# A change to a kernel

A Trainium2 kernel in raw Bass. Each change is traced through the code before it is run; then its result is given, and at the end why.

## The inputs

From the reference program:

~~~python
kernel_name = 'mk_gnn_ffn_d1_gnn_r32_0327f9'
~~~

The reference program's inputs, by name, type and shape:

~~~text
x: float32 [3125, 256]
src: int32 [53125]
dst: int32 [53125]
L0_gnn_W1: float32 [256, 512]
L0_gnn_b1: float32 [512]
L0_gnn_g1: float32 [512]
L0_gnn_bt1: float32 [512]
L0_gnn_W2: float32 [512, 256]
L0_gnn_b2: float32 [256]
L0_gnn_g2: float32 [256]
L0_gnn_bt2: float32 [256]
L0_gnn_eps_gin: float32 []
L0_ffn_Wr: float32 [256, 8]
L0_ffn_br: float32 [8]
L0_ffn_ln_g: float32 [8, 256]
L0_ffn_ln_b: float32 [8, 256]
L0_ffn_W1: float32 [8, 256, 1024]
L0_ffn_b1: float32 [8, 1024]
L0_ffn_W2: float32 [8, 1024, 256]
L0_ffn_b2: float32 [8, 256]
~~~

## The kernel

This version passes the check below. Parts that the changes do not touch are left out, as marked.

~~~python
from contextlib import ExitStack
import numpy as np
import concourse.bass as bass
from concourse import mybir
F32 = mybir.dt.float32
F16 = mybir.dt.float16
I32 = mybir.dt.int32
U32 = mybir.dt.uint32
ALU = mybir.AluOpType
ACT = mybir.ActivationFunctionType
AX = mybir.AxisListType
N, D, E = 3125, 256, 53125
P = 125
C = N // P
G, S = 5, 5
XG = 4
HID = 2 * D
X, H = 8, 1024
EPS = 1e-5
BW, BJ = 16, 8
NB = C * BJ
HB = NB // 2
U = 3
WIN = U * P
PITCH = 25
NWIN = (E - WIN) // PITCH + 1
EROW = E // P
SEG = EROW // PITCH
KEY = BW * C
WSCALE = 64.0
MAGIC = 12582912.0
PIECES = [(500 * i, min(500, N - 500 * i)) for i in range(7)]
T = 128
CAP = -(-(N + T) // T) * T
NT = -(-2 * N // T) + X
TAB = NT + 3
SPARE = TAB - (-(-2 * N // T))
ROW = D + 1
V_B1, V_LNG, V_LNB = 0, X * 8, X * 8 + 2 * X
V_GB1 = V_LNB + 2 * X
V_GG1, V_GBT1, V_GB2, V_GG2, V_GBT2 = V_GB1 + 4, V_GB1 + 8, V_GB1 + 12, V_GB1 + 14, V_GB1 + 16
NV = V_GB1 + 18
PARTS = 4 * X
EARLY, AFTER_SUM, AFTER_CONV = 8, 10, 20
def width(j):
    return min(BW, P - BW * j)
class Steps:
    def __init__(self, sem):
        self.sem, self.n = sem, 0
    def inc(self, ins):
        ins.then_inc(self.sem, 1)
        self.n += 1
        return self.n
def build(nc, x, src, dst, gW1, gb1, gg1, gbt1, gW2, gb2, gg2, gbt2, eps_gin, Wr, br, ln_g, ln_b,
          W1, b1, W2, b2, out):
    ctx = ExitStack()
    with ctx:
        base = (nc.sbuf_base + 31) // 32 * 32
        top = nc.sbuf_usable_end - 128
        ctx.enter_context(nc.sbuf_tensor("arena", [128, top - base], mybir.dt.uint8))
        at = {"now": base}
        def place(name, shape, dt, offset=None):
            size = int(np.prod(shape[1:])) * mybir.dt.size(dt)
            if offset is None:
                offset = at["now"]
                at["now"] = offset + (size + 31) // 32 * 32
            assert offset + size <= top, (name, offset + size - top)
            return nc.alloc_sbuf_tensor_at(name, shape, dt, offset=offset)
        def sem(name):
            return ctx.enter_context(nc.semaphore(name))
        bank = [ctx.enter_context(nc.psum_tensor(f"bank{i}", [128, 512], F32)) for i in range(8)]
        ident = place("ident", [128, 128], F32)
# ... lines 73 to 140 left out
        WSZ = 4 * 2048 * 2
# ... lines 142 to 165 left out
        gW1_sb = place("gW1_sb", [128, 2, HID], F32, o)
        assert wbase + 3 * WSZ + 4 * N * 4 <= o and o + 4096 <= zT_at
        zT = place("zT", [128, 2, N], F32, zT_at)
        cT = zT
# ... lines 170 to 186 left out
        gW2_sb = place("gW2_sb", [128, 4, D], F32, wbase + 2 * WSZ + 8192)
        assert o + 19520 <= zT_at
        o = work
        xs = [place(f"xs{i}", [T, ROW], F32, o + 1056 * i) for i in range(4)]
# ... lines 191 to 202 left out
        window_rows = nc.dram_tensor("window_rows", [NWIN, 2 * WIN], I32).ap()
        h_table = nc.dram_tensor("h_table", [N, D], F32).ap()
        sorted_rows = nc.dram_tensor("sorted_rows", [X * CAP + SPARE * T, ROW], F32).ap()
        results = nc.dram_tensor("results", [2 * N + T, D], F32).ap()
# ... lines 207 to 282 left out
        hi_made = sem("weight_hi_made")
        weights_ready = sem("weights_ready")
        xs_in = [sem(f"xs_in{i}") for i in range(4)]
        xs_turned = sem("xs_turned")
        xe_ready = sem("xe_ready")
        xhi_ready = sem("xe_hi_ready")
        xp_ready = sem("xe_parts_ready")
        hid_summed = sem("hidden_summed")
        act_ready = sem("gelu_ready")
        ahi_ready = sem("gelu_hi_ready")
        ap_ready = sem("gelu_parts_ready")
        y_summed = sem("results_summed")
        ys_ready = sem("results_ready")
        scattered = sem("results_scattered")
        res_in = [sem(f"results_in{i}") for i in range(G)]
# ... lines 298 to 300 left out
        def load_rows(eng, to, of, done):
            eng.dma_start(to[0:112], of[0:112]).then_inc(done, 16)
            eng.dma_start(to[112:P], of[112:P]).then_inc(done, 16)
        def part_of(q):
            e, k = divmod(q, 4)
            if k < 2:
                return W1[e, 128 * k:128 * k + 128, :]
            return W2[e, 512 * (k - 2):512 * (k - 1), :].rearrange("(b p) d -> p b d", p=128)
        def stage_of(q):
            s = stage[q % 3][:, :]
            return s if q % 4 < 2 else s.rearrange("p (b d) -> p b d", d=D)
        def w_at(q, lo):
            e, k = divmod(q, 4)
            o = e * 8192 + (k // 2 * 2 + lo) * 2048 + k % 2 * 1024
            return wts[:, o:o + 1024]
        @block.sync
        def _(sp):
# ... lines 318 to 335 left out
            sp.dma_start(b2_all[:, :, :], bass.AP(b2.tensor, 0, [[0, 128], [D, X], [1, D]])).then_inc(late_in, 16)
            def load_part(q):
                if q >= 3:
                    sp.wait_ge(weights_ready, q - 2)
                sp.dma_start(stage_of(q), part_of(q)).then_inc(stage_in[q % 3], 16)
            for q in range(3):
                load_part(q)
            sp.wait_ge(flag_ready, 1)
            verdict = sp.value_load(flag[0:1, 0:1], min_val=0, max_val=1 << 20)
            with sp.If(verdict == 0):
                sp.nop()
            with sp.Else():
                sp.wait_ge(h_ready, C)
                load_rows(sp, src_nat[:, :], src.rearrange("(p t) -> p t", p=P), fb_in)
                h_t = h_table.rearrange("(c p) d -> p c d", p=P)
                sp.dma_start(h_t[:, :, :], h32[:, :, :]).then_inc(fb_in, 16)
            for q in range(3, EARLY + 3):
                load_part(q)
            sp.wait_ge(pads_ready, 2)
            for k in range(SPARE):
                r = X * CAP + T * k
                sp.dma_start(sorted_rows[r:r + T, :], pad_row[:, :]).then_inc(pads_out, 16)
            sp.wait_ge(zT_ready, C)
            sp.dma_start(gW2_sb[:, :, :], gW2.rearrange("(k p) n -> p k n", p=128)).then_inc(gW2_in, 16)
            def load_again(g):
                o = S * (g % XG)
                load_rows(sp, xagain[:, o:o + S, :], x_t[:, S * g:S * g + S, :], xagain_in)
            for g in range(XG):
                load_again(g)
            for q in range(EARLY + 3, AFTER_CONV + 3):
                load_part(q)
            sp.wait_ge(x2_ready, S)
            load_again(XG)
            sp.wait_ge(table_ready, 3)
            for e in range(X):
                r = sp.value_load(pad_at[0:1, e:e + 1], min_val=0, max_val=X * CAP - T)
                sp.dma_start(sorted_rows[bass.ds(r, T), :], pad_row[:, :]).then_inc(pads_out, 16)
            sp.wait_ge(rows_out, 16 * 2 * C)
            sp.wait_ge(pads_out, 16 * (X + SPARE))
            def load_tile(i, b):
                r = sp.value_load(tile_row[0:1, bass.ds(i, 1)], min_val=0, max_val=X * CAP + (SPARE - 1) * T)
                sp.dma_start(xs[b][:, :], sorted_rows[bass.ds(r, T), :]).then_inc(xs_in[b], 16)
            for i in range(4):
                load_tile(i, i)
            for i in range(12):
                if i + AFTER_CONV + 3 < PARTS:
                    load_part(i + AFTER_CONV + 3)
                sp.wait_ge(scattered, 16 * (i + 1))
                load_tile(i + 4, i % 4)
            with sp.Fori(0, (NT - 1 - 12) // 4) as it:
                for k in range(4):
                    i = it * 4 + (12 + k)
                    sp.wait_ge(scattered, i * 16 + 16)
                    load_tile(i + 4, k)
            sp.wait_ge(scattered, 16 * NT)
            for k in range(4):
                sp.wait_ge(xs_in[k], 16 * (TAB // 4))
            r_t = results[0:2 * N, :].rearrange("(k c p) d -> p k c d", p=P, k=2)
            for g in range(G):
                for k in range(2):
                    load_rows(sp, res[:, k, S * g:S * g + S, :], r_t[:, k, S * g:S * g + S, :], res_in[g])
            o_t = out.rearrange("(c p) d -> p c d", p=P)
            for g in range(G):
                sp.wait_ge(mixed, 2 * S * (g + 1))
                load_rows(sp, o_t[:, S * g:S * g + S, :], x2[:, S * g:S * g + S, :], stored)
            sp.wait_ge(stored, 32 * G)
        @block.gpsimd
        def _(pool):
            g = nc.gpsimd
            g.memset(wait_src[:, :], 0.0).then_inc(made, 1)
            g.memset(ident[:, :], 0.0).then_inc(made, 1)
            g.memset(ones16[:, :], 1.0).then_inc(made, 1)
            g.memset(ones[:, :], 1.0).then_inc(made, 1)
            g.memset(before16[:, :], 1.0).then_inc(made, 1)
            g.memset(upto[:, :], 1.0).then_inc(made, 1)
            g.iota(node0[:, :], pattern=[[P, C + 1], [BW, BJ]], base=0, channel_multiplier=0,
                   allow_small_or_imprecise_dtypes=True).then_inc(made, 1)
            g.iota(key_iota[:, :], pattern=[[1, KEY]], base=0, channel_multiplier=0,
                   allow_small_or_imprecise_dtypes=True).then_inc(made, 1)
            pool.wait_ge(made, 8)
            g.affine_select(out=ident[:, :], in_=ident[:, :], compare_op=ALU.not_equal, fill=1.0, base=0,
                            pattern=[[-1, 128]], channel_multiplier=1).then_inc(turned_made, 1)
            for n, edges in enumerate((dst, src)):
# ... lines 419 to 444 left out
            def carry_wait(done):
                g.tensor_tensor(after_wait[:, :], wait_src[:, :], wait_src[:, :], ALU.add).then_inc(done, 1)
            pool.wait_ge(flag_ready, 1)
            verdict = pool.value_load(flag[0:1, 0:1], min_val=0, max_val=1 << 20)
            with pool.If(verdict == 0):
                pool.nop()
            with pool.Else():
                pool.wait_ge(fb_in, 48)
                with pool.Fori(0, EROW) as t:
                    pool.wait_ge(fb_index_ready, t + 1)
                    carry_wait(fb_waited)
# ... lines 456 to 458 left out
                    pool.wait_ge(fb_waited, t + 1)
            def split(q):
                s = stage[q % 3]
                pool.wait_ge(stage_in[q % 3], 16 * (q // 3 + 1))
                g.tensor_scalar(s[:, :], s[:, :], WSCALE, 1.0, ALU.mult, ALU.mult).then_inc(w_scaled, 1)
                pool.wait_ge(w_scaled, q + 1)
                g.tensor_scalar(w_at(q, 0), s[:, :], 1.0, 1.0, ALU.mult, ALU.mult).then_inc(hi_made, 1)
                pool.wait_ge(hi_made, q + 1)
                g.tensor_tensor(w_at(q, 1), s[:, :], w_at(q, 0), ALU.subtract).then_inc(weights_ready, 1)
            for q in range(EARLY):
                split(q)
            pool.wait_ge(zT_ready, C)
            for q in range(EARLY, AFTER_SUM):
                split(q)
            pool.wait_ge(c_summed, 14)
            for q in range(AFTER_SUM, AFTER_CONV):
                split(q)
            for c in range(C):
                s = c % S
                if s == 0:
                    pool.wait_ge(rows_ready, c // S + 1)
                for k in range(2):
                    g.indirect_dma_start(out=sorted_rows, out_offset=bass.IndirectOffsetOnAxis(
                        ap=sloti[:, k, s:s + 1], axis=0), in_=rows[:, s, k, :], in_offset=None)\
                        .then_inc(rows_out, 16)
            def scatter(i, b, r):
                if not isinstance(i, int) or i:
                    pool.wait_ge(scattered, i * 16)
                    pool.wait_ge(waited, i)
                pool.wait_ge(ys_ready, i + 1)
                carry_wait(waited)
                g.indirect_dma_start(out=results, out_offset=bass.IndirectOffsetOnAxis(
                    ap=xs[r][:, D:ROW].bitcast(I32), axis=0), in_=ys[b][:, :], in_offset=None)\
                    .then_inc(scattered, 16)
            pool.wait_ge(rows_out, 16 * 2 * C)
            for i in range(13):
                if i + AFTER_CONV < PARTS:
                    split(i + AFTER_CONV)
                scatter(i, i % 2, i % 4)
            with pool.Fori(0, (NT - 13) // 4) as it:
                for k in range(4):
                    i = it * 4 + (13 + k)
                    scatter(i, (13 + k) % 2, (13 + k) % 4)
        @block.vector
        def _(v):
            d = nc.vector
            vs = Steps(vec)
            def ordered():
                v.wait_ge(vec, vs.n)
            v.wait_ge(dst_in, 48)
            vs.inc(d.memset(bad[:, :], 0.0))
            vs.inc(d.tensor_copy(dstf[:, :], dst_nat[:, :]))
            ordered()
            vs.inc(d.tensor_tensor(over[:, 0:EROW - 1], dstf[:, 0:EROW - 1], dstf[:, 1:EROW], ALU.is_gt))
            vs.inc(d.tensor_tensor(bad[0:P - 1, 1:2], dstf[0:P - 1, EROW - 1:EROW], next_dst[0:P - 1, :],
                                   ALU.is_gt))
            ordered()
            v.wait_ge(made, 8)
            vs.inc(d.tensor_reduce(bad[:, 0:1], over[:, 0:EROW - 1], AX.X, ALU.add))
            seg = dstf[:, :].rearrange("p (k s) -> p k s", s=PITCH)
            first_node = node0[:, 0:NB].unsqueeze(1).to_broadcast([P, SEG, NB])
            next_node = node0[:, 1:NB + 1].unsqueeze(1).to_broadcast([P, SEG, NB])
            vs.inc(d.tensor_tensor(last_cmp[:, :, :], first_node,
                                   seg[:, :, PITCH - 1:PITCH].to_broadcast([P, SEG, NB]), ALU.is_gt))
            d.tensor_tensor(first_cmp[:, :, :], next_node, seg[:, :, 0:1].to_broadcast([P, SEG, NB]),
                            ALU.is_gt).then_inc(cmp_ready, 1)
            v.wait_ge(starts_summed, 1)
            vs.inc(d.tensor_copy(cnt[:, :], bank[0][0:HB, 0:6]))
            ordered()
            vs.inc(d.tensor_scalar_min(startf[:, :], cnt[:, 0:2], float(NWIN - 1)))
            ordered()
            d.tensor_copy(starti[:, :], startf[:, :]).then_inc(starts_ready, 1)
            vs.inc(d.tensor_tensor(missed[:, :], cnt[:, 2:4], startf[:, :], ALU.subtract))
            ordered()
            d.tensor_scalar(missed[:, :], missed[:, :], float(WIN // PITCH), None, ALU.is_gt)\
                .then_inc(starts_ready, 1)
            def parts(n):
                sl = slice(S * n, S * n + S)
                v.wait_ge(h_ready, S * n + S)
                vs.inc(d.tensor_copy(h16[:, sl, 0:D], h32[:, sl, :]))
                ordered()
                d.tensor_tensor(h16[:, sl, D:2 * D], h32[:, sl, :], h16[:, sl, 0:D], ALU.subtract)\
                    .then_inc(parts_ready, 1)
# ... lines 542 to 561 left out
            def window_keys(i):
                v.wait_ge(win_in[i], 16)
                dcol, scol = win[i][:, 0:WIN], win[i][:, WIN:2 * WIN]
                vs.inc(d.tensor_scalar(wq[i][:, :], scol, -(P - 1) / 2.0, 1.0 / P, ALU.add, ALU.mult))
                vs.inc(d.tensor_scalar(wkey[i][:, :], dcol, cnt[:, 4 + i:5 + i], float(C), ALU.subtract, ALU.mult))
                ordered()
                vs.inc(d.tensor_scalar(wq[i][:, :], wq[i][:, :], MAGIC, MAGIC, ALU.add, ALU.subtract))
                ordered()
                vs.inc(d.scalar_tensor_tensor(out=wlow[i][:, :], in0=wq[i][:, :], scalar=-float(P), in1=scol,
                                              op0=ALU.mult, op1=ALU.add))
                d.tensor_tensor(wkey[i][:, :], wkey[i][:, :], wq[i][:, :], ALU.add).then_inc(keys_made, 1)
# ... lines 573 to 590 left out
            def chunk(c, b):
                static = isinstance(c, int)
                if not static or c >= 2:
                    v.wait_ge(onehots_ready, c * BJ - BJ)
                d.tensor_copy(kc[b][:, 0, :, :], keys[:, bass.ds(c * BJ, BJ), :]).then_inc(kc_ready, 1)
                d.tensor_copy(kc[b][:, 1, :, :], lows[:, bass.ds(c * BJ, BJ), :]).then_inc(kc_ready, 1)
                v.wait_ge(kc_ready, c * 2 + 2)
                for j in range(BJ):
                    n = C * width(j)
                    if not static or c >= 1:
                        v.wait_ge(block_summed, c * BJ + (j + 1 - BJ))
                    for u in range(U):
# ... lines 603 to 606 left out
                    last.then_inc(onehots_ready, 1)
                    if j == 4 and (not static or c >= 2):
                        z(c - 2, b)
            def z(c, b):
                v.wait_ge(sums_ready, c + 1)
                if not isinstance(c, int) or c >= 2:
                    v.wait_ge(z_turned, c - 1)
                d.scalar_tensor_tensor(out=zs[b][:, :], in0=h32[:, bass.ds(c, 1), :].rearrange("p a d -> p (a d)"),
                                       scalar=eps1[:, 0:1], in1=bank[b][0:P, 0:D], op0=ALU.mult,
                                       op1=ALU.add).then_inc(z_ready, 1)
            v.wait_ge(flag_ready, 1)
            verdict = v.value_load(flag[0:1, 0:1], min_val=0, max_val=1 << 20)
            with v.If(verdict == 0):
                ordered()
                v.wait_ge(parts_ready, G)
                for c in range(3):
                    chunk(c, c % 2)
                with v.Fori(0, (C - 3) // 2) as i:
                    chunk(i * 2 + 3, 1)
                    chunk(i * 2 + 4, 0)
                z(C - 2, 1)
                z(C - 1, 0)
            with v.Else():
                ordered()
                v.wait_ge(fb_in, 48)
                v.wait_ge(parts_ready, G)
                d.memset(agg[:, :, :], 0.0).then_inc(fb_zero, 1)
                v.wait_ge(fb_zero, 1)
                with v.Fori(0, EROW) as t:
                    d.tensor_copy(fb_index[:, :], src_nat[:, bass.ds(t, 1)]).then_inc(fb_index_ready, 1)
                    v.wait_ge(fb_gathered, t * 16 + 16)
                    d.tensor_copy(fb_dst[:, :], dstf[:, bass.ds(t, 1)]).then_inc(fb_zero, 1)
                    with v.Fori(0, C) as c:
                        v.wait_ge(fb_zero, t + 2)
                        d.tensor_tensor(fb_rel[:, :], fb_dst[:, :], node0[:, bass.ds(c * BJ, 1)], ALU.subtract)\
# ... lines 642 to 648 left out
                        v.wait_ge(fb_added, t * C + c + 1)
                with v.Fori(0, C) as c:
                    a = agg[:, bass.ds(c, 1), :].rearrange("p a d -> p (a d)")
                    hc = h32[:, bass.ds(c, 1), :].rearrange("p a d -> p (a d)")
# ... lines 653 to 681 left out
            def add_x(n):
                for s in range(S):
                    c = S * n + s
                    v.wait_ge(u_turned, c + 1)
                    d.tensor_tensor(x2[:, c, :], bank[3 + c % 2][0:P, 0:D],
                                    xagain[:, c % (XG * S), :], ALU.add)\
                        .then_inc(x2_ready, 1)
            def row_stats(n, which, of, ready):
                first = vs.n
                for s in range(S):
                    ready(s)
                    vs.inc(d.bn_stats(stats[which][:, s, :], of(s)))
                for s in range(S):
                    v.wait_ge(vec, first + s + 1)
                    vs.inc(d.bn_aggr(mv[which][:, s, :], stats[which][:, s, :]))
                ordered()
                d.tensor_scalar_add(var_eps[which][:, :], mv[which][:, :, 1], EPS).then_inc(var2_ready, 1)
            def row_scales(n, which):
                v.wait_ge(std2_ready, 2 * n + which + 1)
                vs.inc(d.reciprocal(rstd[which][:, :], std[which][:, :]))
                ordered()
                d.scalar_tensor_tensor(out=shift[which][:, :], in0=mv[which][:, :, 0], scalar=-1.0,
                                       in1=rstd[which][:, :], op0=ALU.mult, op1=ALU.mult).then_inc(norm2_ready, 1)
# ... lines 705 to 752 left out
                for k in range(2):
                    vs.inc(d.tensor_tensor(picked[:, k, :, :], slot[:, :, :], hot[:, k, :, :], ALU.mult))
                ordered()
                vs.inc(d.tensor_reduce(slotf[:, :, :], picked[:, :, :, :], AX.X, ALU.add))
                ordered()
                d.tensor_copy(sloti[:, :, :], slotf[:, :, :]).then_inc(rows_ready, 1)
            v.wait_ge(counted, 1)
            vs.inc(d.tensor_scalar(steps[:, 0:1], bank[2][0:X, 0:1], T / 2 - 0.5, 1.0 / T, ALU.add, ALU.mult))
            d.tensor_tensor(pad_at[0:1, :], bank[2][0:1, 8:8 + X], expert_row[0:1, :], ALU.add)\
                .then_inc(table_ready, 1)
            ordered()
            d.tensor_scalar(steps[:, 1:2], steps[:, 0:1], MAGIC, MAGIC, ALU.add, ALU.subtract)\
                .then_inc(tiles_ready, 1)
            v.wait_ge(tiles_ready, 1)
            vs.inc(d.tensor_scalar(steps[:, 2:3], steps[:, 1:2], -float(T), float(CAP), ALU.mult, ALU.add))
            v.wait_ge(ends_summed, 1)
            vs.inc(d.tensor_copy(steps[:, 3:4], bank[2][0:X, 16:17]))
            ordered()
            vs.inc(d.tensor_scalar(passed[:, 0, :], tile_no[:, :], steps[:, 3:4], steps[:, 2:3], ALU.is_ge, ALU.mult))
            d.tensor_scalar(passed[:, 1, :], tile_no[:, :], steps[:, 3:4], None, ALU.is_ge).then_inc(tiles_ready, 1)
            v.wait_ge(tiles_summed, 1)
            d.scalar_tensor_tensor(out=tile_row[:, :], in0=tile_no[0:1, :], scalar=float(T),
                                   in1=bank[2][0:1, 32:32 + TAB], op0=ALU.mult, op1=ALU.add).then_inc(table_ready, 1)
            d.tensor_scalar_min(tile_expert[:, :], bank[2][0:1, 128:128 + TAB], float(X - 1)).then_inc(table_ready, 1)
            v.wait_ge(mix_exp, 1)
            vs.inc(d.tensor_scalar_add(gap_sum[:, :], gap_exp[:, :], 1.0))
            ordered()
            vs.inc(d.reciprocal(mix[:, 0, :], gap_sum[:, :]))
            ordered()
            vs.inc(d.tensor_tensor(mix[:, 1, :], gap_exp[:, :], mix[:, 0, :], ALU.mult))
            v.wait_ge(table_ready, 3)
            def experts_of(i, n):
                return nc.values_load_multi_w_load_instructions(
                    tile_expert[0:1, bass.ds(i, n)], engines=[mybir.EngineType.DVE], min_val=0, max_val=X - 1)[1]
            def tile_input(i, b, e):
                v.wait_ge(xs_turned, i + 1)
                if not isinstance(i, int) or i >= 2:
                    v.wait_ge(xp_ready, i - 1)
                for k in range(2):
                    ins = d.tensor_scalar(xe[b][:, k, :], bank[6 + b][:, T * k:T * k + T],
                                          vcols[:, bass.ds(e * 2 + (V_LNG + k), 1)],
                                          vcols[:, bass.ds(e * 2 + (V_LNB + k), 1)], ALU.mult, ALU.add)
                ins.then_inc(xe_ready, 1)
                v.wait_ge(xe_ready, i + 1)
                if not isinstance(i, int) or i >= 2:
                    v.wait_ge(hid_summed, i * 2 - 2)
                d.tensor_copy(xp[b][:, 0, :, :], xe[b][:, :, :]).then_inc(xhi_ready, 1)
                v.wait_ge(xhi_ready, i + 1)
                d.tensor_tensor(xp[b][:, 1, :, :], xe[b][:, :, :], xp[b][:, 0, :, :], ALU.subtract)\
                    .then_inc(xp_ready, 1)
            def tile_act(i, b, h):
                hb = slice(4 * h, 4 * h + 4)
                v.wait_ge(act_ready, i * 2 + (h + 1))
                if not isinstance(i, int) or i >= 2:
                    v.wait_ge(y_summed, i - 1)
                d.tensor_copy(ap_[b][:, 0, hb, :], act[:, hb, :]).then_inc(ahi_ready, 1)
                v.wait_ge(ahi_ready, i * 2 + (h + 1))
                d.tensor_tensor(ap_[b][:, 1, hb, :], act[:, hb, :], ap_[b][:, 0, hb, :], ALU.subtract)\
                    .then_inc(ap_ready, 1)
            def tile_result(i, b, e):
                v.wait_ge(y_summed, i + 1)
                if not isinstance(i, int) or i >= 2:
                    v.wait_ge(scattered, i * 16 - 16)
                d.scalar_tensor_tensor(out=ys[b][:, :], in0=bank[4 + b][:, 0:D], scalar=1.0 / WSCALE,
                                       in1=b2_all[:, bass.ds(e, 1), :].rearrange("p a d -> p (a d)"),
                                       op0=ALU.mult, op1=ALU.add).then_inc(ys_ready, 1)
            def tile_step(i, b, e):
                tile_act(i, b, 1)
                tile_input(i + 2, b, e[2])
                tile_act(i + 1, 1 - b, 0)
                tile_result(i, b, e[0])
            e = experts_of(0, 6)
            tile_input(0, 0, e[0])
            tile_input(1, 1, e[1])
            tile_act(0, 0, 0)
            for k in range(4):
                tile_step(k, k % 2, e[k:k + 3])
            with v.Fori(0, (NT - 1) // 4 - 1) as it:
                e = experts_of(it * 4 + 4, 6)
                for k in range(4):
                    tile_step(it * 4 + (4 + k), k % 2, e[k:k + 3])
            tile_act(NT - 1, 0, 1)
            tile_result(NT - 1, 0, experts_of(NT - 1, 1)[0])
            for g in range(G):
                v.wait_ge(res_in[g], 64)
                for k in range(2):
                    for s in range(S):
                        c = S * g + s
                        if k:
                            v.wait_ge(mixed, 2 * S * g + s + 1)
                        d.scalar_tensor_tensor(out=x2[:, c, :], in0=res[:, k, c, :], scalar=mix[:, k, c:c + 1],
                                               in1=x2[:, c, :], op0=ALU.mult, op1=ALU.add).then_inc(mixed, 1)
        @block.scalar
        def _(a):
            s_ = nc.scalar
            for n in range(G):
                b = n % 2
                a.wait_ge(var_ready, n + 1)
                s_.activation(std[b][:, :], var_eps[b][:, :], ACT.Sqrt).then_inc(std_ready, 1)
                a.wait_ge(norm_ready, n + 1)
                for s in range(S):
                    c = S * n + s
                    s_.activation(h32[:, c, :], xraw[:, c, :], ACT.Identity, scale=rstd[b][:, s:s + 1],
                                  bias=shift[b][:, s:s + 1]).then_inc(h_ready, 1)
            def chunk(c, b):
                static = isinstance(c, int)
                for j in range(BJ):
                    a.wait_ge(block_summed, c * BJ + (j + 1))
                    if j == 0 and (not static or c >= 2):
                        a.wait_ge(sums_ready, c - 1)
                    n = width(j)
                    s_.activation(counts[b][:, :, BW * j:BW * j + n],
                                  bank[5 + j % 2][0:P, 0:C * n].rearrange("p (n h) -> p h n", h=C),
                                  ACT.Copy).then_inc(counts_ready, 1)
                    if j == 7 and (not static or c >= 2):
                        store_zT(c - 2)
            def store_zT(c):
                a.wait_ge(z_turned, c + 1)
                s_.activation(zT[:, :, bass.ds(c * P, P)], bank[2][:, 0:2 * P].rearrange("p (k n) -> p k n", k=2),
                              ACT.Copy).then_inc(zT_ready, 1)
            a.wait_ge(flag_ready, 1)
            verdict = a.value_load(flag[0:1, 0:1], min_val=0, max_val=1 << 20)
            with a.If(verdict == 0):
                for c in range(3):
                    chunk(c, c % 2)
                with a.Fori(0, (C - 3) // 2) as i:
                    chunk(i * 2 + 3, 1)
                    chunk(i * 2 + 4, 0)
                store_zT(C - 2)
                store_zT(C - 1)
            with a.Else():
                with a.Fori(0, C) as c:
                    a.wait_ge(fb_turned, c + 1)
                    s_.activation(zT[:, :, bass.ds(c * P, P)],
                                  bank[2][:, 0:2 * P].rearrange("p (k n) -> p k n", k=2),
                                  ACT.Copy).then_inc(zT_ready, 1)
            def deviation(m):
                a.wait_ge(bn_var_ready, m + 1)
                s_.activation(bn_std[:, m:m + 1], bn_var[:, m:m + 1], ACT.Sqrt).then_inc(bn_std_ready, 1)
            for m in range(4):
                for i, (c0, n) in enumerate(PIECES):
                    q = 7 * m + i
                    a.wait_ge(t_summed, q + 1)
                    s_.activation(tT[:, m, c0:c0 + n], bank[3 + q % 4][:, 0:n], ACT.Identity,
                                  bias=vcols[:, V_GB1 + m:V_GB1 + m + 1]).then_inc(t_ready, 1)
                    if i == 1 and m:
                        deviation(m - 1)
                    if i == 3 and m:
                        a.wait_ge(bn_ready, m)
                        s_.activation(tT[:, m - 1, :], tT[:, m - 1, :], ACT.Relu, scale=bn_scale[:, m - 1:m],
# ... lines 903 to 905 left out
            def store_c(i):
                c0, n = PIECES[i]
                for f in range(2):
                    r = 2 * i + f
                    a.wait_ge(c_summed, r + 1)
                    s_.activation(cT[:, f, c0:c0 + n], bank[(0, 1, 2, 7)[r % 4]][:, 0:n], ACT.Identity,
                                  bias=vcols[:, V_GB2 + f:V_GB2 + f + 1]).then_inc(c_ready, 1)
# ... lines 913 to 921 left out
            def relu_tile(c):
                b = c % 2
                if c >= 2:
                    a.wait_ge(u_turned, c - 1)
                for f in range(2):
                    ins = s_.activation(uS[b][:, f, :], cT[:, f, P * c:P * c + P], ACT.Relu,
                                        scale=bn_scale[:, 4 + f:5 + f], bias=bn_shift[:, 4 + f:5 + f])
                ins.then_inc(u_ready, 1)
# ... lines 930 to 934 left out
                if n + 1 < G:
                    for c in range(S * n + S, S * n + 2 * S):
                        relu_tile(c)
                a.wait_ge(norm2_ready, 2 * n + 1)
                for s in range(S):
                    c = S * n + s
                    if n:
                        a.wait_ge(rows_ready, n)
                        a.wait_ge(y_turned, S * n)
                    s_.activation(y[:, s, :], x2[:, c, :], ACT.Identity, scale=rstd[0][:, s:s + 1],
                                  bias=shift[0][:, s:s + 1]).then_inc(y_ready, 1)
                a.wait_ge(var2_ready, 2 * n + 2)
                s_.activation(std[1][:, :], var_eps[1][:, :], ACT.Sqrt).then_inc(std2_ready, 1)
                for s in range(S):
                    c = S * n + s
                    a.wait_ge(y_turned, c + 1)
                    s_.activation(yT[c % 2][:, :, :], bank[5 + c % 2][:, 0:2 * P].rearrange("p (k n) -> p k n", k=2),
                                  ACT.Copy).then_inc(yT_ready, 1)
            a.wait_ge(rows_ready, G)
            s_.activation(gap_exp[:, :], gap[:, :], ACT.Exp).then_inc(mix_exp, 1)
            a.wait_ge(table_ready, 3)
            def experts_of(i, n):
                return nc.values_load_multi_w_load_instructions(
                    tile_expert[0:1, bass.ds(i, n)], engines=[mybir.EngineType.Activation], min_val=0,
                    max_val=X - 1)[1]
            def gelu(i, b, e):
                for h in range(2):
                    a.wait_ge(hid_summed, i * 2 + (h + 1))
                    if not isinstance(i, int) or i >= 1:
                        a.wait_ge(ap_ready, i * 2 - 2 + (h + 1))
                    for q in range(4 * h, 4 * h + 4):
                        ins = s_.activation(act[:, q, :], bank[2 * b + h][:, T * (q % 4):T * (q % 4) + T],
                                            ACT.Gelu, scale=1.0 / WSCALE,
                                            bias=vcols[:, bass.ds(e * 8 + (V_B1 + q), 1)])
                    ins.then_inc(act_ready, 1)
            gelu(0, 0, experts_of(0, 1)[0])
            with a.Fori(0, (NT - 1) // 4) as it:
                e = experts_of(it * 4 + 1, 4)
                for k in range(4):
                    gelu(it * 4 + (k + 1), (k + 1) % 2, e[k])
        @block.tensor
        def _(pe):
            t = nc.tensor
            pe.wait_ge(made, 8)
            pe.wait_ge(turned_made, 1)
            pe.wait_ge(cmp_ready, 1)
            for i in range(2):
                hb = slice(HB * i, HB * i + HB)
                for col, of in ((i, last_cmp), (2 + i, first_cmp)):
                    for k in range(SEG):
                        t.matmul(bank[0][0:HB, col:col + 1], of[:, k, hb], ones16[0:P, 0:1],
                                 start=(k == 0), stop=(k == SEG - 1))
                last = t.matmul(bank[0][0:HB, 4 + i:5 + i], node0[0:1, hb], ones[0:1, 0:1], start=True, stop=True)
            last.then_inc(starts_summed, 1)
            pe.wait_ge(small_in, 160)
            t.transpose(bank[5][:, 0:NV], vrows[:, :], ident[0:NV, 0:NV]).then_inc(vecs_turned, 1)
            for i in range(2):
                pe.wait_ge(keys_made, i + 1)
                pe.wait_ge(vec, 1)
                for u in range(U):
                    t.transpose(bank[1 + i][0:P, HB * u:HB * u + HB], wkey[i][:, P * u:P * u + P], ident[0:HB, 0:HB])
                    last = t.transpose(bank[3 + i][0:P, HB * u:HB * u + HB], wlow[i][:, P * u:P * u + P],
                                       ident[0:HB, 0:HB])
            last.then_inc(keys_turned, 1)
            pe.wait_ge(starts_ready, 2)
            flags = ((bad[:, 0:1], P), (bad[:, 1:2], P), (missed[:, 0:1], HB), (missed[:, 1:2], HB))
            for n, (of, k) in enumerate(flags):
                last = t.matmul(bank[0][0:1, 8:9], of, ones[0:k, 0:1], start=(n == 0), stop=(n == 3))
            last.then_inc(flag_summed, 1)
            SHARE = [0, 3, 3, 4, 4, 4, 4, 3]
            def dense(c, b, k0, k1):
                for k in range(k0, k1):
                    for part in range(2):
                        last = t.matmul(bank[b][0:P, 0:D], counts[b][:, k, :], h16[:, k, D * part:D * part + D],
                                        start=(k == 0 and part == 0), stop=(k == C - 1 and part == 1))
                if k1 == C:
                    last.then_inc(sums_ready, 1)
            def turn_z(c, b):
                pe.wait_ge(z_ready, c + 1)
                if not isinstance(c, int) or c >= 1:
                    pe.wait_ge(zT_ready, c)
                for k in range(2):
                    last = t.transpose(bank[2][:, P * k:P * k + P], zs[b][:, 128 * k:128 * k + 128], ident[0:P, 0:P])
                last.then_inc(z_turned, 1)
            def chunk(c, b):
                static = isinstance(c, int)
                k0 = 0
                for j in range(BJ):
                    n = C * width(j)
                    pe.wait_ge(onehots_ready, c * BJ + (j + 1))
                    if not static or c or j >= 2:
                        pe.wait_ge(counts_ready, c * BJ + (j - 1))
                    for u in range(U):
                        last = t.matmul(bank[5 + j % 2][0:P, 0:n], low_hot[:, j, u, :], key_hot[:, j, u, 0:n],
                                        start=(u == 0), stop=(u == U - 1))
                    last.then_inc(block_summed, 1)
                    if static and c == 0:
                        continue
                    if j == 1:
                        pe.wait_ge(counts_ready, c * BJ)
                        if not static or c >= 3:
                            pe.wait_ge(z_ready, c - 2)
                    dense(c - 1, 1 - b, k0, k0 + SHARE[j])
                    k0 += SHARE[j]
                    if j == 6 and (not static or c >= 2):
                        turn_z(c - 2, b)
            pe.wait_ge(flag_ready, 1)
            verdict = pe.value_load(flag[0:1, 0:1], min_val=0, max_val=1 << 20)
            with pe.If(verdict == 0):
                pe.wait_ge(parts_ready, G)
                for c in range(3):
                    chunk(c, c % 2)
                with pe.Fori(0, (C - 3) // 2) as i:
                    chunk(i * 2 + 3, 1)
                    chunk(i * 2 + 4, 0)
# ... lines 1050 to 1053 left out
                turn_z(C - 1, 0)
            with pe.Else():
                with pe.Fori(0, EROW) as n:
                    with pe.Fori(0, C) as c:
                        pe.wait_ge(fb_hot_ready, n * C + c + 1)
                        t.matmul(bank[1][0:P, 0:D], fb_hot[:, :], gathered[:, :], start=True, stop=True)\
                            .then_inc(fb_summed, 1)
                with pe.Fori(0, C) as c:
                    pe.wait_ge(fb_z, c + 1)
                    for k in range(2):
# ... lines 1064 to 1093 left out
            def turn_u(c):
                b = c % 2
                pe.wait_ge(u_ready, c + 1)
                if c >= 2:
                    pe.wait_ge(x2_ready, c - 1)
                for k in range(2):
                    last = t.transpose(bank[3 + b][0:P, 128 * k:128 * k + 128], uS[b][:, k, :], ident[:, :])
                last.then_inc(u_turned, 1)
            for c in range(S):
                turn_u(c)
            for n in range(G):
# ... lines 1105 to 1107 left out
                def turn_y(s):
                    c = S * n + s
                    pe.wait_ge(y_ready, c + 1)
                    if c >= 2:
                        pe.wait_ge(yT_ready, c - 1)
                    for k in range(2):
                        last = t.transpose(bank[5 + c % 2][:, P * k:P * k + P], y[:, s, 128 * k:128 * k + 128],
                                           ident[0:P, 0:P])
                    last.then_inc(y_turned, 1)
                turn_y(0)
                for s in range(S):
# ... lines 1119 to 1121 left out
                    pe.wait_ge(yT_ready, c + 1)
                    if n and s == 0:
                        pe.wait_ge(both_ready, n)
                    o = bank[0][0:P, X * s:X * s + X]
# ... lines 1126 to 1139 left out
            pe.wait_ge(rows_ready, G)
            t.matmul(bank[2][0:X, 0:1], chosen[:, :], ones16[0:P, 0:1], start=True, stop=True)
            t.matmul(bank[2][0:1, 8:8 + X], ones16[0:P, 0:1], chosen[:, :], start=True, stop=True)\
                .then_inc(counted, 1)
            pe.wait_ge(tiles_ready, 1)
            t.matmul(bank[2][0:X, 16:17], upto[:, :], steps[:, 1:2], start=True, stop=True).then_inc(ends_summed, 1)
            pe.wait_ge(tiles_ready, 2)
            for k in range(2):
                last = t.matmul(bank[2][0:1, 32 + 96 * k:32 + 96 * k + TAB], ones[0:X, 0:1], passed[:, k, :],
                                start=True, stop=True)
            last.then_inc(tiles_summed, 1)
            pe.wait_ge(table_ready, 3)
            def turn_rows(r, b, laps):
                pe.wait_ge(xs_in[r], laps * 16 + 16)
                for k in range(2):
                    last = t.transpose(bank[6 + b][:, T * k:T * k + T], xs[r][:, 128 * k:128 * k + 128], ident[:, :])
                last.then_inc(xs_turned, 1)
            W_AT = 8192
            def hidden_terms(e, b, h):
                for q in range(4 * h, 4 * h + 4):
                    terms = [(wlo, xlo, k) for wlo, xlo in ((0, 0), (0, 1), (1, 0)) for k in range(2)]
                    for n, (wlo, xlo, k) in enumerate(terms):
                        yield t.matmul(bank[2 * b + h][:, T * (q % 4):T * (q % 4) + T],
                                       wts[:, bass.ds(e * W_AT + (wlo * 2048 + k * 1024 + 128 * q), 128)],
                                       xp[b][:, xlo, k, :], start=(n == 0), stop=(n == 5))
            def result_terms(e, b, h):
                for q in range(4 * h, 4 * h + 4):
                    for n, (alo, wlo) in enumerate(((0, 0), (1, 0), (0, 1))):
                        yield t.matmul(bank[4 + b][:, 0:D], ap_[b][:, alo, q, :],
                                       wts[:, bass.ds(e * W_AT + ((2 + wlo) * 2048 + D * q), D)],
                                       start=(q == 0 and n == 0), stop=(q == 7 and n == 2))
            def experts_of(i, n):
                return nc.values_load_multi_w_load_instructions(
                    tile_expert[0:1, bass.ds(i, n)], engines=[mybir.EngineType.PE], min_val=0, max_val=X - 1)[1]
            def tile_step(i, k, laps, e, e1):
                b, b1 = k % 2, (k + 1) % 2
                static = isinstance(i, int)
                pe.wait_ge(xe_ready, i + 1)
                turn_rows((k + 2) % 4, b, laps + (k + 2) // 4)
                pe.wait_ge(weights_ready, e1 * 4 + 4)
                pe.wait_ge(xp_ready, i + 2)
                if not static or i >= 2:
                    pe.wait_ge(ys_ready, i - 1)
                for h in range(2):
                    if not static or i >= 1:
                        pe.wait_ge(act_ready, i * 2 - 2 + (h + 1))
                    pe.wait_ge(ap_ready, i * 2 + (h + 1))
                    hid, res_ = hidden_terms(e1, b1, h), result_terms(e, b, h)
                    for _ in range(12):
                        next(hid)
                        last = next(hid)
                        last_result = next(res_)
                    last.then_inc(hid_summed, 1)
                last_result.then_inc(y_summed, 1)
            turn_rows(0, 0, 0)
            turn_rows(1, 1, 0)
            e = experts_of(0, 5)
            pe.wait_ge(weights_ready, e[0] * 4 + 4)
            pe.wait_ge(xp_ready, 1)
            for h in range(2):
                for last in hidden_terms(e[0], 0, h):
                    pass
                last.then_inc(hid_summed, 1)
            for k in range(4):
                tile_step(k, k, 0, e[k], e[k + 1])
            with pe.Fori(0, (NT - 1) // 4 - 1) as it:
                e = experts_of(it * 4 + 4, 5)
                for k in range(4):
                    tile_step(it * 4 + (4 + k), k, it + 1, e[k], e[k + 1])
            e = experts_of(NT - 1, 1)
            for h in range(2):
                pe.wait_ge(ap_ready, (NT - 1) * 2 + h + 1)
                for last in result_terms(e[0], 0, h):
                    pass
            last.then_inc(y_summed, 1)
_INS = ['x', 'src', 'dst', 'L0_gnn_W1', 'L0_gnn_b1', 'L0_gnn_g1', 'L0_gnn_bt1', 'L0_gnn_W2', 'L0_gnn_b2',
        'L0_gnn_g2', 'L0_gnn_bt2', 'L0_gnn_eps_gin', 'L0_ffn_Wr', 'L0_ffn_br', 'L0_ffn_ln_g', 'L0_ffn_ln_b',
        'L0_ffn_W1', 'L0_ffn_b1', 'L0_ffn_W2', 'L0_ffn_b2']
def kernel(**inputs):
    import numpy as _np
    import concourse.bacc as _bacc
    from concourse import mybir as _mybir
    from concourse.bass_utils import run_bass_kernel_spmd as _run
    nc = _bacc.Bacc("TRN2", target_bir_lowering=False, num_devices=1)
    arrays, args = {}, []
    for name in _INS:
        a = _np.ascontiguousarray(inputs[name])
        if a.ndim == 0:
            a = a.reshape(1)
        arrays[f"in_{name}_dram"] = a
        args.append(nc.dram_tensor(f"in_{name}_dram", a.shape, _mybir.dt.from_np(a.dtype), kind="ExternalInput").ap())
    args.append(nc.dram_tensor("out_0_dram", (N, D), _mybir.dt.float32, kind="ExternalOutput").ap())
    build(nc, *args)
    r = _run(nc, [arrays], core_ids=[0])
    return r.results[0]["out_0_dram"]
~~~

## The check

Each version is built for the chip and then run in the instruction-level simulator with its race detector on. The run must end, and the outputs must be finite and agree with the reference within bounds. A version can fail by a data race, a semaphore race, a deadlock, NaN or inf, wrong values, a read of memory that it has not written, or a refusal by the build. The simulator fills memory that was never written with NaN and refuses most reads of bytes that still belong to an earlier tile.

## Change 1, to the kernel above

~~~diff
--- before.py
+++ after.py
@@ -33,6 +33,8 @@
 T = 128
 CAP = -(-(N + T) // T) * T
 NT = -(-2 * N // T) + X
+LAP = 8
+assert (NT - 1) % LAP == 0 and LAP % 4 == 0
 TAB = NT + 3
 SPARE = TAB - (-(-2 * N // T))
 ROW = D + 1
@@ -786,16 +788,12 @@
                     tile_expert[0:1, bass.ds(i, n)], engines=[mybir.EngineType.DVE], min_val=0, max_val=X - 1)[1]
             def tile_input(i, b, e):
                 v.wait_ge(xs_turned, i + 1)
-                if not isinstance(i, int) or i >= 2:
-                    v.wait_ge(xp_ready, i - 1)
                 for k in range(2):
                     ins = d.tensor_scalar(xe[b][:, k, :], bank[6 + b][:, T * k:T * k + T],
                                           vcols[:, bass.ds(e * 2 + (V_LNG + k), 1)],
                                           vcols[:, bass.ds(e * 2 + (V_LNB + k), 1)], ALU.mult, ALU.add)
                 ins.then_inc(xe_ready, 1)
                 v.wait_ge(xe_ready, i + 1)
-                if not isinstance(i, int) or i >= 2:
-                    v.wait_ge(hid_summed, i * 2 - 2)
                 d.tensor_copy(xp[b][:, 0, :, :], xe[b][:, :, :]).then_inc(xhi_ready, 1)
                 v.wait_ge(xhi_ready, i + 1)
                 d.tensor_tensor(xp[b][:, 1, :, :], xe[b][:, :, :], xp[b][:, 0, :, :], ALU.subtract)\
@@ -803,8 +801,6 @@
             def tile_act(i, b, h):
                 hb = slice(4 * h, 4 * h + 4)
                 v.wait_ge(act_ready, i * 2 + (h + 1))
-                if not isinstance(i, int) or i >= 2:
-                    v.wait_ge(y_summed, i - 1)
                 d.tensor_copy(ap_[b][:, 0, hb, :], act[:, hb, :]).then_inc(ahi_ready, 1)
                 v.wait_ge(ahi_ready, i * 2 + (h + 1))
                 d.tensor_tensor(ap_[b][:, 1, hb, :], act[:, hb, :], ap_[b][:, 0, hb, :], ALU.subtract)\
@@ -821,16 +817,16 @@
                 tile_input(i + 2, b, e[2])
                 tile_act(i + 1, 1 - b, 0)
                 tile_result(i, b, e[0])
-            e = experts_of(0, 6)
+            e = experts_of(0, LAP + 2)
             tile_input(0, 0, e[0])
             tile_input(1, 1, e[1])
             tile_act(0, 0, 0)
-            for k in range(4):
+            for k in range(LAP):
                 tile_step(k, k % 2, e[k:k + 3])
-            with v.Fori(0, (NT - 1) // 4 - 1) as it:
-                e = experts_of(it * 4 + 4, 6)
-                for k in range(4):
-                    tile_step(it * 4 + (4 + k), k % 2, e[k:k + 3])
+            with v.Fori(0, (NT - 1) // LAP - 1) as it:
+                e = experts_of(it * LAP + LAP, LAP + 2)
+                for k in range(LAP):
+                    tile_step(it * LAP + (LAP + k), k % 2, e[k:k + 3])
             tile_act(NT - 1, 0, 1)
             tile_result(NT - 1, 0, experts_of(NT - 1, 1)[0])
             for g in range(G):
@@ -968,10 +964,10 @@
                                             bias=vcols[:, bass.ds(e * 8 + (V_B1 + q), 1)])
                     ins.then_inc(act_ready, 1)
             gelu(0, 0, experts_of(0, 1)[0])
-            with a.Fori(0, (NT - 1) // 4) as it:
-                e = experts_of(it * 4 + 1, 4)
-                for k in range(4):
-                    gelu(it * 4 + (k + 1), (k + 1) % 2, e[k])
+            with a.Fori(0, (NT - 1) // LAP) as it:
+                e = experts_of(it * LAP + 1, LAP)
+                for k in range(LAP):
+                    gelu(it * LAP + (k + 1), (k + 1) % 2, e[k])
         @block.tensor
         def _(pe):
             t = nc.tensor
@@ -1173,16 +1169,8 @@
                     tile_expert[0:1, bass.ds(i, n)], engines=[mybir.EngineType.PE], min_val=0, max_val=X - 1)[1]
             def tile_step(i, k, laps, e, e1):
                 b, b1 = k % 2, (k + 1) % 2
-                static = isinstance(i, int)
-                pe.wait_ge(xe_ready, i + 1)
                 turn_rows((k + 2) % 4, b, laps + (k + 2) // 4)
-                pe.wait_ge(weights_ready, e1 * 4 + 4)
-                pe.wait_ge(xp_ready, i + 2)
-                if not static or i >= 2:
-                    pe.wait_ge(ys_ready, i - 1)
                 for h in range(2):
-                    if not static or i >= 1:
-                        pe.wait_ge(act_ready, i * 2 - 2 + (h + 1))
                     pe.wait_ge(ap_ready, i * 2 + (h + 1))
                     hid, res_ = hidden_terms(e1, b1, h), result_terms(e, b, h)
                     for _ in range(12):
@@ -1193,19 +1181,21 @@
                 last_result.then_inc(y_summed, 1)
             turn_rows(0, 0, 0)
             turn_rows(1, 1, 0)
-            e = experts_of(0, 5)
+            e = experts_of(0, LAP + 1)
             pe.wait_ge(weights_ready, e[0] * 4 + 4)
             pe.wait_ge(xp_ready, 1)
             for h in range(2):
                 for last in hidden_terms(e[0], 0, h):
                     pass
                 last.then_inc(hid_summed, 1)
-            for k in range(4):
+            for k in range(LAP):
+                pe.wait_ge(weights_ready, e[k + 1] * 4 + 4)
                 tile_step(k, k, 0, e[k], e[k + 1])
-            with pe.Fori(0, (NT - 1) // 4 - 1) as it:
-                e = experts_of(it * 4 + 4, 5)
-                for k in range(4):
-                    tile_step(it * 4 + (4 + k), k, it + 1, e[k], e[k + 1])
+            pe.wait_ge(weights_ready, PARTS)
+            with pe.Fori(0, (NT - 1) // LAP - 1) as it:
+                e = experts_of(it * LAP + LAP, LAP + 1)
+                for k in range(LAP):
+                    tile_step(it * LAP + (LAP + k), k, it * (LAP // 4) + LAP // 4, e[k], e[k + 1])
             e = experts_of(NT - 1, 1)
             for h in range(2):
                 pe.wait_ge(ap_ready, (NT - 1) * 2 + h + 1)
~~~

### Trace

1. The diff, hunk by hunk.
- Constants: `LAP = 8` and an assert on `(NT - 1) % LAP`.
- `tile_input`: drops the waits on `xp_ready` (`xe[b]`) and `hid_summed` (`xp[b]`).
- `tile_act`: drops the wait on `y_summed` (`ap_[b]`).
- Vector loops: unroll 4 to 8; `experts_of` reads LAP + 2 entries.
- Scalar loop: unroll 8, LAP entries.
- PE `tile_step`: drops the waits on `xe_ready` (bank 6+b), `weights_ready` (`wts`), `xp_ready` (`xp`), `ys_ready` (bank 4+b) and `act_ready` (banks 2b1+h).
- PE driver: 8 static steps, each preceded by `weights_ready >= e[k+1]*4+4`, then one `pe.wait_ge(weights_ready, PARTS)`, then the loop with a new laps formula.

2. Constants. 2N = 6250 and ceil(6250/128) = 49, so NT = 57. NT - 1 = 56 = 7*8, so the assert holds. TAB = 60, SPARE = 11, PARTS = 32. Each engine's loop makes (56/8) - 1 = 6 trips after 8 static steps. Scalar makes 7 trips after `gelu(0)`.

3. Indices. The last vector trip (it = 5) starts at tile 48 and reads entries 48..57, inside 60. PE reads 48..56. Scalar's last trip reads 49..56. For PE laps, step i = 8it+8+k turns tile i+2, which sits in buffer (k+2)%4 at lap 2it+2+(k+2)//4. The call passes `it * (LAP // 4) + LAP // 4`, which is 2it+2, and `tile_step` adds (k+2)//4. At it = 0, k = 0 this gives tile 10, buffer 2, lap 2, wait 48. That is the third load of `xs[2]` (tiles 2, 6, 10). At the static step k = 7, tile 9 is buffer 1, lap 2. Both agree, and parity b = k%2 holds because LAP is even.

4. `xp_ready >= i-1` in `tile_input(i)`: can `xe[b]` be rewritten while tile i-2's subtract still reads it? The remaining `xs_turned >= i+1` is met by `turn_rows` in PE step i-2. Before it, PE passed step i-3's wait `ap_ready >= 2i-4`, i.e. `tile_act(i-3, 1)`. Vector issues that in its step i-3, after `tile_input(i-2)` in its step i-4. The Trainium skill describes the Vector queue as strict FIFO. The act's subtract also follows a wait on `ahi_ready`, so another Vector instruction completed in between. For i = 2, PE had waited `xp_ready >= 1` directly. Closed.

5. `hid_summed >= 2i-2`: can `xp[b]` be rewritten while hidden(i-2) reads it? Hidden(i-2) is issued in PE step i-3, or in the prologue for i = 2. The transposes for tile i come later in PE step i-2. The Trainium skill's TensorE page states that matmuls start and complete in program order, so `xs_turned >= i+1` covers it.

6. `y_summed >= i-1` in `tile_act(i, h)`: result(i-2) reads `ap_[b]`. The act waits `act_ready >= 2i+h+1`. Gelu(i,h) waited `hid_summed >= 2i+h+1`, raised in PE step i-1, after every matmul of step i-2. Same PE completion rule; closed.

7. PE `xe_ready >= i+1`: does `turn_rows` for tile i+2 overwrite bank 6+b while Vector reads tile i from it? The previous PE step waited `ap_ready >= 2i`, which is `tile_act(i-1, 1)`. Vector issues it after `tile_input(i)`, which itself contains `v.wait_ge(xe_ready, i + 1)`. At i = 0, `pe.wait_ge(xp_ready, 1)` does the work. No overlap on the bank.

8. PE `xp_ready >= i+2`: step i reads `xp[b1]` of tile i+1 after `ap_ready >= 2i+1`. Vector's order in step i-1 is act(i-1,1), input(i+1), act(i,0), result(i-1), so act(i,0) follows the subtract that fills `xp`. Its final instruction runs only after another Vector instruction (`ahi_ready`) has completed. Step 0 has input(1) before act(0,0). Ordered.

9. PE `ys_ready >= i-1`: result(i) reuses bank 4+b, which `tile_result(i-2)` reads. That read ends Vector's step i-2, ahead of act(i-1,1) and act(i,0), so `ap_ready >= 2i+1` covers it. PE `act_ready >= 2(i-1)+h+1`: `ap_ready >= 2i+h+1` rests on `act_ready >= 2i+h+1`, a later gelu of the same half. Both covered.

10. Weights: can PE read `wts` before it is filled? The static waits use `e[k+1]*4+4`, covering tiles 1..8, and the prologue covers tile 0. The loop's tiles 9..56 rest on `weights_ready >= 32`. Data is therefore safe, but when can 32 be reached? Pool is the only writer: `g.tensor_tensor(w_at(q, 1), ...).then_inc(weights_ready, 1)`, one per `split`. Splits 0..19 precede the row scatter. The other 12 come in
`for i in range(13): if i + AFTER_CONV < PARTS: split(i + AFTER_CONV); scatter(i, i % 2, i % 4)`.
So part 20+i follows `scatter(i-1)`, and each scatter contains `pool.wait_ge(ys_ready, i + 1)`.

11. Values at the PE wait. After static steps 0..7, PE has raised `y_summed` to 8 and `hid_summed` to 18 (tiles 0..8). Vector's `tile_result(7)` can run, giving `ys_ready` = 8. `tile_result(8)` needs `y_summed >= 9`, raised only by PE step 8, which is inside the Fori after the PARTS wait. Pool, trip by trip:
- i = 0: split(20) gives 21, scatter(0) needs `ys_ready` 1.
- i = 7: split(27) gives 28, scatter(7) needs 8, which is met.
- i = 8: split(28) gives 29, scatter(8) needs 9, which is never met.

Splits 29, 30 and 31 lie behind it in Pool's program order, so `weights_ready` stops at 29 and PE waits for 32.

12. Is there another way out? SP's `load_part` for q up to 31 only fills stages; `load_part(31)` sits at i = 8 and does not raise `weights_ready`. Scalar can finish gelu(8) from `hid_summed` 18. Vector can do act(8,0) after that. It then enters `tile_step(8)` and performs act(8,1); `tile_input(10)` needs `xs_turned` 11, while PE has turned tiles 0..9, so the count is 10. Vector stops there, before `tile_result(8)`. The cycle is PE (`weights_ready` 32), Pool (`ys_ready` 9), Vector (`xs_turned` 11, later `y_summed` 9), PE. No count in it depends on routing data or timing. The former wait `e1*4+4` asked only for the expert in use, so it let step 8 run with fewer parts ready.

13. Could a static wait block earlier? For step k it would need an expert whose parts come too late. With about 781 rows per expert, tiles 0..8 use roughly experts 0 and 1, so waits of 4 or 8 are met by the first 20 splits. Skewed routing would only give larger tiles of early experts or an earlier stop of the same kind.

14. Register use grows to 10 expert values on Vector; the Trainium skill does not say how many fit, and nothing printed shows a limit. The left-out parts of `chunk` and the norm groups are not involved in this cycle.

15. Weighing: the removed waits are all covered transitively. The hoisted `pe.wait_ge(weights_ready, PARTS)` cannot be satisfied with only eight tiles' results issued, since Pool needs eleven to reach its last split. This occurs on every schedule and before any output is stored. The forecast is a hang, with a build refusal over registers as the small remaining alternative.

Verdict before the run: it deadlocks (chance of passing: 2 in 100).

### Result

The version deadlocked.

~~~text
DeadlockException: Deadlock detected!
simulate(): machine quiescent with 6 timeline(s) still parked — deadlock:
  Core 0: PL waits for DVE, DVE waits for PE, PE waits for PL.
  The program has branches, so an instruction said to be still to come may never run.
  Core 0: PL is stuck at I-1279 (TensorTensor, kernel.py:448): results_ready (Sem198) is 8 and must be >= 9. DVE I-3505 (TensorScalarPtr, kernel.py:812) would add 1, but comes 12 instructions after I-13309, where DVE is stuck; 8 more instructions would add to it.
  Core 0: DVE is stuck at I-13309 (FusedRegOps, just before kernel.py:792): xs_turned (Sem189) is 10 and must be >= 11. PE I-10029 (Matmult, kernel.py:1151) would add 1, but comes 24 instructions after I-9925, where PE is stuck; 7 more instructions would add to it.
  Core 0: PE is stuck at I-9925 (RegisterMove, just before kernel.py:1168): weights_ready (Sem184) is 29 and must be >= 32. PL I-1288 (TensorTensor, kernel.py:469) would add 1, but comes 5 instructions after I-1279, where PL is stuck; 2 more instructions would add to it.
  Core 0: SP is stuck at I-608 (TensorLoad, kernel.py:378): results_scattered (Sem199) is 128 and must be >= 144. PL I-1282 (DMACopy, kernel.py:492) would add 16, but comes 2 instructions after I-1279, where PL is stuck; 8 more instructions would add to it.
  Core 0: ACT is stuck at I-4771 (RegisterAlu, just before kernel.py:962): hidden_summed (Sem193) is 18 and must be >= 19. PE I-10209 (Matmult, kernel.py:1158) would add 1, but comes 83 instructions after I-9925, where PE is stuck; 15 more instructions would add to it.
~~~

## Trying a fix

Steps 10 to 12 found this fault. PE is parked at `pe.wait_ge(weights_ready, PARTS)` with Sem184 at 29 of 32; PL's Sem198 is 8 of 9; DVE's Sem189 is 10 of 11. The repair must ask each loop step only for its expert's parts.

~~~diff
--- before.py
+++ after.py
@@ -1192,8 +1192,8 @@
                 pe.wait_ge(weights_ready, e[k + 1] * 4 + 4)
                 tile_step(k, k, 0, e[k], e[k + 1])
-            pe.wait_ge(weights_ready, PARTS)
             with pe.Fori(0, (NT - 1) // LAP - 1) as it:
                 e = experts_of(it * LAP + LAP, LAP + 1)
                 for k in range(LAP):
+                    pe.wait_ge(weights_ready, e[k + 1] * 4 + 4)
                     tile_step(it * LAP + (LAP + k), k, it * (LAP // 4) + LAP // 4, e[k], e[k + 1])
             e = experts_of(NT - 1, 1)
~~~

Before step i Vector can finish `tile_result(i-1)`, so Pool can reach `weights_ready` 21+i, and tile i+1 needs only its expert's count, as before the change. Pool then gets past scatter(8) and finishes its splits. The new risks are PE registers, since nine expert values now feed one more expression each in the loop, and a race over a dropped wait that the hang hid. The dropped waits look covered by in-order completion, so a pass is likely. Chance of passing: 88 in 100.

The patched version passed the check.

The run confirms that the per-expert wait in the loop ends the hang and that the other dropped waits pass here; it was not run on a chip. The patch cures the fault and gives up only the hoist. "The repair must ask each loop step only for its expert's parts" is too strong: moving Pool's splits and SP's `load_part` calls to earlier trips is another place. Progress still depends on the routing, as before the change. Of the nine expert values that PE reads per trip, only eight feed the restored wait: `e[k + 1]` never names `e[0]`.

## Why change 1 failed

A wait can be met only if the producer reaches its count on the results issued before that wait. This comes from the code's counts and program order. Before the change, `e1 * 4 + 4` asked only for the parts of the expert in use. A chip would likely hang too (not run).

The trace in hindsight. The forecast was right, and steps 10 to 12 decided it. Step 2 is false in "Each engine's loop makes (56/8) - 1 = 6 trips": this holds for Vector and PE, while Scalar makes 7, as that step then says. Step 13's claim about skewed routing was a guess, and its "larger tiles of early experts" is false: every tile has `T` rows, so an expert with more rows gets more tiles. The patched version keeps the other removed waits out, so under this check steps 4 to 9 and the register doubt of step 14 are settled; the chip is not.

To carry over. When a wait is moved earlier or made to ask for a higher count, count how far the producer can get on the results issued before that wait, following every engine whose program order interleaves production with consuming those results.
